# A change to a kernel

A Trainium2 kernel in raw Bass. Each change is traced through the code before it is run; then its result is given, and at the end why.

## The inputs

The reference program's inputs, by name, type and shape:

~~~text
x: float32 [16, 128, 256]
ctx_2048: float32 [16, 128, 256]
L0_attn_wq: float32 [256, 256]
L0_attn_wk: float32 [256, 256]
L0_attn_wv: float32 [256, 256]
L0_attn_wo: float32 [256, 256]
L0_attn_bern_u: float32 [1, 16]
L0_ffn_router_w: float32 [32, 256]
L0_ffn_e_bias: float32 [32]
L0_ffn_W_gate: float32 [32, 256, 128]
L0_ffn_W_up: float32 [32, 256, 128]
L0_ffn_W_down: float32 [32, 128, 256]
L0_ffn_shared_gate: float32 [256, 256]
L0_ffn_shared_up: float32 [256, 256]
L0_ffn_shared_down: float32 [256, 256]
L1_attn_W_key: float32 [64, 256]
L1_attn_W_value: float32 [64, 256]
L1_attn_W_output: float32 [256, 64]
L1_attn_W_shift: float32 [256, 256]
L1_attn_gate: float32 [256]
L1_attn_time_decay: float32 [64]
L1_attn_time_first: float32 [64]
L1_attn_ln_gamma: float32 [256]
L1_attn_ln_beta: float32 [256]
L1_ffn_router_w: float32 [256, 8]
L1_ffn_gate_up_w: float32 [8, 256, 256]
L1_ffn_down_w: float32 [8, 128, 256]
L1_ffn_shared_gate_w: float32 [256, 128]
L1_ffn_shared_up_w: float32 [256, 128]
L1_ffn_shared_down_w: float32 [128, 256]
~~~

## The kernel

This version passes the check below. Parts that the changes do not touch are left out, as marked.

~~~python
from contextlib import ExitStack
import concourse.bass as bass
from concourse import mybir
F32 = mybir.dt.float32
I32 = mybir.dt.int32
U32 = mybir.dt.uint32
ALU = mybir.AluOpType
ACT = mybir.ActivationFunctionType
AX = mybir.AxisListType
NB, T, D = 16, 128, 256
KT = D // 128
EPS = 1e-5
# ... lines 13 to 20 left out
CONST_AT, CONST_COLS = {}, 0
# ... lines 22 to 68 left out
EX1, TOP1, I1 = 8, 2, 128
EXS = EX1 + 1
REGION1 = NB * T + T
TILES1 = NB * TOP1 + EX1 - 1
ROWS1 = EX1 * REGION1 + (EX1 - 1) * T
ROW1 = D + 1
def await_count(eng, sem, count):
    if isinstance(count, int) and count <= 0:
        return
    eng.wait_ge(sem, count)
# ... lines 79 to 86 left out
        self.sem, self.base, self.n = sem, 0, 0
    def did(self, ins):
        ins.then_inc(self.sem, 1)
        self.n += 1
# ... lines 91 to 94 left out
def pipeline(eng, step, head, unroll, last_phase, count=None, per_step=0, total=NB,
             past=0, per_turn=None, begun=0, between=None):
# ... lines 97 to 114 left out
        count.base, count.n = base + turns * n0, 0
# ... lines 116 to 119 left out
def decoder_kernel(nc, A, out):
    with ExitStack() as ctx:
        def keep(name, shape, dt=F32):
            return ctx.enter_context(nc.sbuf_tensor(name, shape, dt))
        def sem(name):
            return ctx.enter_context(nc.semaphore(name))
        bank = ctx.enter_context(nc.psum_tensor("bank", [128, 8, 512], F32))
# ... lines 127 to 130 left out
        rstd = keep("rstd", [128, NB])
# ... lines 132 to 134 left out
        def table(name, rows=128):
            at, width = CONST_AT[name]
            return const[0:rows, at:at + width]
# ... lines 138 to 144 left out
        dve_chain, act_chain = Count(sem("dve_done")), Count(sem("act_done"))
# ... lines 146 to 157 left out
        c_e = keep("c_e", [128, 2, 2, 4, 2 * D])
# ... lines 159 to 161 left out
        c_sq = c_q1[:, 0].rearrange("p o m -> p (o m)")
# ... lines 163 to 169 stand in the diff
            "sT_in_psum", "e_ready", "vT_ready", "pv_done", "inv_ready", "att_ready", "h_ready", "sqc_ready",
# ... lines 171 to 173 left out
        def sb(name, shape, dt=F32):
            return scope.enter_context(nc.sbuf_tensor(name, shape, dt))
# ... lines 176 to 182 left out
        ones = table("ones")
# ... lines 184 to 203 left out
        a_vp = sb("a_vp", [NK0, H0, 32])
# ... lines 205 to 234 left out
        wgu = sb("wgu", [128, EXS, KT, 2 * I0])
# ... lines 236 to 244 left out
        RG = 4
# ... lines 246 to 252 left out
        r_top = sb("r_top", [128, RG, 8])
        r_topi = sb("r_topi", [128, RG, 8], U32)
# ... lines 255 to 284 left out
        slots_zero, y_zero, y_used = sem("slots_zero"), sem("y_zero"), sem("y_used")
# ... lines 286 to 320 left out
        (f_loaded, f_pe, f_h_ready, f_hT_in_psum, f_hT_ready, f_shift_in_psum, f_xs_ready, f_var_ready,
         f_rstd_ready, f_z_ready, f_zT_in_psum, f_zT_ready, f_kv_in_psum, f_k_ready, f_wkvx_ready,
         f_state_ready, f_out_in_psum, f_gate_exp, f_setup) = (sem(x) for x in (
             "f_loaded", "f_pe", "f_h_ready", "f_hT_in_psum", "f_hT_ready", "f_shift_in_psum",
             "f_xs_ready", "f_var_ready", "f_rstd_ready", "f_z_ready", "f_zT_in_psum", "f_zT_ready",
# ... lines 326 to 353 stand in the diff
        o_y = both[:, 0:NB * TOP1 * D].rearrange("p (b k d) -> p b k d", b=NB, k=TOP1)
        l_sig = m_sig[:, :, :].rearrange("p a b -> p (a b)")
        l_hid = [r_t[:, :, :, :].rearrange("p a b c -> p (a b c)"), m_wdn[:, :, :].rearrange("p a b -> p (a b)")]
# ... lines 357 to 362 left out
        xp1_dram = nc.dram_tensor("xp1_dram", (ROWS1, ROW1), F32).ap()
# ... lines 364 to 374 left out
        def stats(dve, count, b, ready=None, way=0):
# ... lines 376 to 379 left out
        def stats_part(dve, count, b, part, ready=None, way=0):
# ... lines 381 to 389 left out
        def pool_rstd(pool, b, done, stats_of=None, ready=None):
            await_count(pool, stats_of or stats_ready, done + b + 1)
# ... lines 392 to 476 left out
        def attn_scalar(act):
            nc.scalar.preload_act_table_set("natural_log_exp_and_others")
            count = act_chain
            def step(n, u, uses):
# ... lines 481 to 492 left out
                if live(n, 0):
# ... lines 494 to 496 left out
                    nc.scalar.copy(a_hT[:, p0], src).then_inc(a_hT_ready, 1)
                    nc.scalar.copy(a_hTk[:, p0, :, 0:SINK], src[:, :, 0:SINK]).then_inc(a_hT_ready, 1)
                    nc.scalar.copy(a_hTk[:, p0, :, SINK:NK0], src[:, :, REC0:T]).then_inc(a_hT_ready, 1)
                if live(n, 3):
                    act.wait_ge(a_s_shifted, n - 2)
                    nc.scalar.activation(a_p[:, p1], a_p[:, p1], ACT.Exp,
                                         scale=HD0 ** -0.5).then_inc(a_p_ready, 1)
                if live(n, 1):
                    act.wait_ge(a_qkv_in_psum, n)
                    await_count(act, a_vp_ready, 2 * (n - VBUF))
                    nc.scalar.copy(a_v[:, (u - 1) % VBUF, :], bank[0:NK0, 2, 0:D]).then_inc(a_v_ready, 1)
                if live(n, 5):
# ... lines 509 to 512 left out
                    nc.scalar.activation(a_inv[:, :], a_inv[:, :], ACT.Exp,
                                         scale=-1.0).then_inc(a_inv_ready, 1)
            pipeline(act, step, 8, 4, 5, count, 1)
        def attn_vector(dve):
            count = dve_chain
            def step(n, u, uses):
# ... lines 519 to 525 left out
                if live(n, 0):
                    dve.wait_ge(rstd_ready, n + 1)
                    await_count(dve, a_hT_in_psum, n - 1)
                    nc.vector.tensor_scalar(a_h[:, p0, :], x_sb[:, n, :], moments[:, n, 0:1],
                                            rstd[:, bass.ds(n, 1)], ALU.subtract, ALU.mult).then_inc(a_h_ready, 1)
# ... lines 531 to 553 left out
                if live(n, 3):
# ... lines 555 to 559 left out
                    nc.vector.tensor_tensor(
                        a_p[:, p1].rearrange("p (b h) k -> p b h k", b=4), s_bank,
                        a_max[:, :].rearrange("p (b h) -> p b h", b=4).unsqueeze(3)
                        .to_broadcast([128, 4, 4, NK0]), ALU.subtract).then_inc(a_s_shifted, 1)
# ... lines 564 to 581 left out
                if live(n, 1):
# ... lines 583 to 587 left out
                    half = HD0 // 2
# ... lines 589 to 593 left out
                    count.did(nc.vector.tensor_tensor(
                        a_cos[:, :].rearrange("p (h c) -> p h c", h=heads), raw,
                        rope_cos.unsqueeze(1).to_broadcast([128, heads, HD0]), ALU.mult))
                    count.sync(dve)
                    nc.vector.tensor_tensor(a_qk[:, p1, :], a_cos[:, :], a_rot[:, :],
                                            ALU.add).then_inc(a_qk_ready, 1)
# ... lines 600 to 606 stand in the diff
                        nc.vector.tensor_tensor(
                            a_vp[:, :, :].rearrange("p (j o) c -> p j o c", o=2)[
# ... lines 609 to 655 left out
        def cross0_tensor(pe, done):
# ... lines 657 to 716 left out
            pe.wait_ge(pad_ready, 3)
            for t in range(NB + 3):
# ... lines 719 to 722 left out
                if t >= 3:
                    pe.wait_ge(S["vT_ready"], 2 * (t - 2))
                    pe.wait_ge(S["e_ready"], HX * (t - 3) + 4)
                    if t == 3:
                        pe.wait_ge(x_ready, done)
# ... lines 728 to 741 left out
        def exps(act, b, c, banks, par, scale):
            for j in range(4):
# ... lines 744 to 746 left out
                nc.scalar.activation(c_e[:, b % 2, par, j, :], bank[:, banks[j], :], ACT.Exp,
                                     scale=scale).then_inc(cross["e_ready"], 1)
# ... lines 749 to 752 left out
        def inverse(act):
            act_chain.sync(act)
            nc.scalar.activation(c_inv[:, :], c_inv[:, :], ACT.Exp, scale=-1.0).then_inc(cross["inv_ready"], 1)
        def cross0_scalar(act):
            S = cross
            for t in range(NB + 4):
                if t >= 4:
                    inverse_log(act, t - 4, 0)
                if 1 <= t <= NB:
                    act.wait_ge(S["mT_in_psum"], t)
                    await_count(act, S["q1_ready"], t - 1)
# ... lines 764 to 769 stand in the diff
        def attend(dve, b, c, pv, done):
            dve.wait_ge(cross["inv_ready"], c + 1)
            await_count(dve, x_ready, done + b)
            nc.vector.tensor_tensor(c_att[:, :], bank[:, pv, 0:D], c_inv[:, :],
                                    ALU.mult).then_inc(cross["att_ready"], 1)
        def cross0_vector(dve, done):
            S, count = cross, dve_chain
            def row_max(t, par, j):
                dve.wait_ge(S["s_in_psum"], HX * t + 4 * par + j + 1)
                if par == 0 and j == 0:
                    dve.wait_ge(pad_ready, 3)
                    await_count(dve, S["mT_in_psum"], t - 1)
                at = parity_rows(par, j)
# ... lines 783 to 786 left out
            for t in range(NB + 4):
                b = t - 4
                for par in range(2):
                    for j in range(4):
# ... lines 791 to 794 left out
                        if b >= 0 and par == 1 and j < 3:
                            if j == 0:
                                dve.wait_ge(x_ready, done + b + 1)
# ... lines 798 to 813 left out
        def cross0_prepare(pool, b):
# ... lines 815 to 819 left out
            for par in range(2):
                nc.gpsimd.tensor_scalar(
                    c_k[:, b % 4, par, :], c_ctx[:, b % 2, :], table("parity")[:, par:par + 1],
                    table("one_row")[:, par:par + 1], ALU.mult, ALU.add).then_inc(S["k_ready"], 1)
# ... lines 824 to 836 left out
        def cross0_gpsimd(pool, rdone):
            S = cross
            for t in range(NB + 5):
                if 1 <= t <= NB:
# ... lines 841 to 843 left out
                    nc.gpsimd.tensor_tensor(
                        c_q1[:, (t - 1) % 2].rearrange("p o m -> p (o m)"),
                        c_qm[:, (t - 1) % 2].rearrange("p o m -> p (o m)"), c_mx[:, :],
                        ALU.subtract).then_inc(S["q1_ready"], 1)
# ... lines 848 to 886 left out
        def cross1_tensor(pe, done):
            S = cross
            def scores_T(t, par):
# ... lines 890 to 893 left out
                for half in range(2):
                    for j in range(4):
# ... lines 896 to 906 left out
                        mm = nc.tensor.matmul(
                            bank[:, ring1(t, 5 * par + j), half * D:half * D + D],
                            head_rows(c_kn[:, b % 2, half * 128:half * 128 + 128], j),
                            head_rows(c_qn[:, b % 2, par, :], j), start=True, stop=True,
                            tile_position=(32 * j, 0))
                        if half == 1:
                            mm.then_inc(S["sT_in_psum"], 1)
            pe.wait_ge(f_xs_ready, NB)
            pe.wait_ge(f_wkvx_ready, NB)
# ... lines 916 to 922 stand in the diff
                    scores_T(t, 0)
                if t < NB:
# ... lines 925 to 927 left out
                    nc.tensor.matmul(bank[:, ring1(t, 4), :], table("group_ones"), c_sq[:, :],
                                     start=True, stop=True).then_inc(S["ss_in_psum"], 1)
                if 3 <= t < NB + 3:
                    pe.wait_ge(S["vT_ready"], 2 * (NB + t - 2))
                    pe.wait_ge(S["e_ready"], HX * (NB + t - 3) + 4)
                    if t == 3:
                        pe.wait_ge(x_ready, done)
# ... lines 935 to 963 stand in the diff
                    act.wait_ge(S["ss_ready"], t)
# ... lines 965 to 967 left out
                if 1 <= t <= NB:
                    count.sync(act)
                    nc.scalar.activation(c_ss[:, :], c_ss[:, :], ACT.Exp,
                                         scale=-0.5).then_inc(S["inv_norm"], 1)
# ... lines 972 to 975 left out
                if 7 <= t < NB + 7:
# ... lines 977 to 989 stand in the diff
                    await_count(dve, S["unit_ready"], 3 * (t - 1))
                    nc.vector.tensor_scalar(
                        c_h[:, t % 2, :], x_sb[:, t, :], moments[:, t, 0:1], rstd[:, t:t + 1],
                        ALU.subtract, ALU.mult).then_inc(S["h_ready"], 1)
# ... lines 994 to 997 left out
                if 1 <= t <= NB:
# ... lines 999 to 1003 left out
                    for par in range(2):
                        nc.vector.scalar_tensor_tensor(
                            c_qn[:, p1, par, :], c_h[:, p1, :], table("parity")[:, par:par + 1],
# ... lines 1007 to 1011 left out
                                            ALU.max).then_inc(S["ss_ready"], 1)
# ... lines 1013 to 1037 stand in the diff
                    nc.gpsimd.tensor_copy(rows1[:, :, :, D], table("back_to1").rearrange("p (b k) -> p b k", k=TOP1)
                                          ).then_inc(back_to_ready, 1)
# ... lines 1040 to 1049 left out
                    residual(pool, t - 4, NB + t - 4)
                if 2 <= t < NB + 2:
# ... lines 1052 to 1061 stand in the diff
                    load_context(sp, t, NB + t, (cross["unit_ready"], 3 * (t - 1)))
                if t >= 1:
                    load_contextT(sp, t - 1, NB + t - 1)
        def shared_tensor(pe, done):
            def step(n, u, uses):
# ... lines 1067 to 1094 left out
                if live(n, 2):
                    pe.wait_ge(m_hidT_ready, n - 1)
                    await_count(pe, x_ready, done + n - 2)
# ... lines 1098 to 1105 left out
                    nc.tensor.matmul(rank, table("before"), r_chosen[:, :, :], start=True, stop=False)
# ... lines 1107 to 1116 left out
        def shared_scalar(act, done):
            def step(n, u, uses):
                if live(n, 1):
                    act.wait_ge(m_gu_in_psum, n)
                    await_count(act, m_hid_ready, n - 2)
                    nc.scalar.activation(m_sig[:, (u - 1) % 2, :], bank[:, SGU[(u - 1) % 2], 0:SH0],
                                         ACT.Sigmoid).then_inc(m_sig_ready, 1)
# ... lines 1124 to 1134 left out
                if live(n, 0):
                    act.wait_ge(m_logit_in_psum, n + 1)
                    await_count(act, r_taken, uses(RG, RG))
                    nc.scalar.activation(r_score[:, u % RG, :], bank[:, 1, 0:EX0],
                                         ACT.Sigmoid).then_inc(m_s_ready, 1)
# ... lines 1140 to 1142 left out
        def shared_vector(dve, done):
# ... lines 1144 to 1227 left out
            def step(n, u, uses):
                nonlocal experts
                if live(n, 0):
                    dve.wait_ge(rstd_ready, done + n + 1)
                    nc.vector.tensor_scalar(
                        rows[:, n, 0:D], x_sb[:, n, :], moments[:, n, 0:1],
                        rstd[:, bass.ds(n, 1)], ALU.subtract, ALU.mult).then_inc(m_h_ready, 1)
# ... lines 1235 to 1256 left out
            seq(nc.vector.memset(r_seen[:, :], 0.0))
# ... lines 1258 to 1264 stand in the diff
                    pool.wait_ge(m_slot_ready, b // RG + 1)
                    pool.wait_ge(m_h_ready, b + RG)
                for k in range(TOP0):
                    pool.indirect_dma_start(
                        out=xp_dram, out_offset=bass.IndirectOffsetOnAxis(ap=m_slot[:, b, k:k + 1], axis=0),
# ... lines 1270 to 1303 left out
        def expert_scalar(act):
            def step(n, u, uses):
# ... lines 1306 to 1310 left out
                if live(n, 2, EX0):
                    act.wait_ge(d_hidT_in_psum, n - 1)
                    await_count(act, d_y_in_psum, n - 3)
                    nc.scalar.copy(d_hidT[:, u % 2, :], bank[:, 2, 0:CAP]).then_inc(d_hidT_ready, 1)
                if live(n, 1, EX0):
                    act.wait_ge(d_gu_in_psum, n)
                    await_count(act, d_hid_ready, n - 1)
                    nc.scalar.activation(d_sig[:, :], bank[0:CAP, GU[(u - 1) % 2], 0:I0],
                                         ACT.Sigmoid).then_inc(d_sig_ready, 1)
# ... lines 1320 to 1432 left out
        def shift_scalar(act, done):
            count = act_chain
            def step(n, u, uses):
                p0, p1 = u % 2, (u - 1) % 2
                if live(n, 4):
# ... lines 1438 to 1440 left out
                    count.did(nc.scalar.activation(e, bank[0:NS, KV[p0], 0:T], ACT.Exp, bias=f_bias[:, 2:3],
                                                   scale=-1.0))
# ... lines 1443 to 1453 left out
                if live(n, 1):
# ... lines 1455 to 1457 left out
                    half = T // 2
                    nc.scalar.copy(f_hT[:, p1, :, 0:half], src[:, :, half:T]).then_inc(f_hT_ready, 1)
                    nc.scalar.copy(f_hT[:, p1, :, half:T], src[:, :, 0:half]).then_inc(f_hT_ready, 1)
            nc.scalar.preload_act_table_set("natural_log_exp_and_others")
            act.wait_ge(x_ready, done)
# ... lines 1463 to 1470 left out
            nc.scalar.activation(gate, gate, ACT.Exp, scale=-1.0).then_inc(f_gate_exp, 1)
# ... lines 1472 to 1474 left out
        def shift_vector(dve, done, rdone):
            count = dve_chain
            def step(n, u, uses):
                p0, p1 = u % 2, (u - 1) % 2
                if live(n, 3):
                    dve.wait_ge(f_rstd_ready, n - 2)
                    await_count(dve, f_zT_in_psum, n - 3)
                    nc.vector.tensor_scalar(
                        f_z[:, :], f_xs[:, p1, :], f_mom[:, p1, 0:1], f_rstd[:, p1:p1 + 1],
                        ALU.subtract, ALU.mult).then_inc(f_z_ready, 1)
                if live(n, 1):
                    dve.wait_ge(collect_rstd, n)
                    await_count(dve, f_hT_in_psum, n - 2)
                    nc.vector.tensor_scalar(
                        f_h[:, p1, :], x_sb[:, n - 1, :], moments[:, n - 1, 0:1],
                        rstd[:, bass.ds(n - 1, 1)], ALU.subtract, ALU.mult).then_inc(f_h_ready, 1)
# ... lines 1491 to 1524 left out
                if live(n, 5) and not live(n, 0):
                    dve.wait_ge(x_ready, done + n - 4)
                    stats(dve, count, n - 5)
                if live(n, 0):
                    dve.wait_ge(y_in[u % GB], 16 * uses(0, GB))
                    beside = live(n, 5)
                    for k in range(TOP0):
# ... lines 1532 to 1539 left out
                        if beside and k < 3:
                            if k == 0:
                                dve.wait_ge(x_ready, done + n - 4)
# ... lines 1543 to 1573 left out
                    pool_rstd(pool, n, 0, collect_stats, collect_rstd)
# ... lines 1575 to 1581 stand in the diff
        def route_logits(pe, r):
            pe.wait_ge(l_hT_ready, r + 1)
            for t in range(KT):
                mm = nc.tensor.matmul(bank[:, 3, D:D + EX1], l_hT[:, t, r, :], l_wr[:, t, :],
                                      start=(t == 0), stop=(t == KT - 1))
# ... lines 1587 to 1609 stand in the diff
            pe.wait_ge(l_hid_ready, g + 1)
            for q in range(2 * g, 2 * g + 2):
                await_count(pe, x_ready, done + 2 * (q - 1))
                for i in range(2):
                    b = 2 * (q % 2) + i
                    mm = nc.tensor.matmul(bank[:, (2, 5)[q % 2], i * D:i * D + D], l_hid[g % 2][:, b * T:b * T + T],
                                          wdn[:, EX1, :], start=True, stop=True)
                mm.then_inc(l_out_in_psum, 1)
        def keep_hT(act, r):
            act.wait_ge(l_hT_in_psum, r + 1)
            nc.scalar.copy(l_hT[:, :, r, :], bank[:, 3, 0:D].rearrange("p (t c) -> p t c", t=KT)
# ... lines 1621 to 1640 stand in the diff
            nc.vector.tensor_scalar(l_h[:, r % 2, :], x_sb[:, r, :], moments[:, r, 0:1], rstd[:, r:r + 1],
# ... lines 1642 to 1696 stand in the diff
            count.did(nc.vector.tensor_reduce(l_all[:, :], l_chosen[:, :, :].rearrange("p b e -> p e b"), AX.X,
# ... lines 1698 to 1707 stand in the diff
            else:
                ins.then_inc(l_seen_ready, 1)
        def shared_hidden(dve, g):
# ... lines 1711 to 1719 stand in the diff
            nc.vector.tensor_tensor(x_sb[:, 2 * q:2 * q + 2, :].rearrange("p b d -> p (b d)"), bank[:, (2, 5)[q % 2], :],
                                    x_sb[:, 2 * q:2 * q + 2, :].rearrange("p b d -> p (b d)"),
                                    ALU.add).then_inc(x_ready, 2)
        def plan_vector(dve):
            count = dve_chain
            tt, stt = nc.vector.tensor_tensor, nc.vector.scalar_tensor_tensor
# ... lines 1726 to 1734 stand in the diff
            seq(nc.vector.tensor_tensor_scan(l_tiles[:, 1, :], ones[:, 0:EX1], l_tiles[:, 0, :], 0.0,
                                             ALU.mult, ALU.add))
            seq(tt(l_past[:, :, :], table("tile").unsqueeze(2).to_broadcast([128, TILES1, EX1]),
                   l_tiles[:, 1, :].unsqueeze(1).to_broadcast([128, TILES1, EX1]), ALU.is_ge))
            seq(nc.vector.tensor_reduce(l_of[:, 0, :], l_past[:, :, :], AX.X, ALU.add))
            nc.vector.tensor_copy(l_expert[:, :], l_of[:, 0, :]).then_inc(l_plan_ready, 1)
            seq(tt(l_past[:, :, :], l_past[:, :, :],
                   l_tiles[:, 0, :].unsqueeze(1).to_broadcast([128, TILES1, EX1]), ALU.mult))
            seq(nc.vector.tensor_reduce(l_of[:, 1, :], l_past[:, :, :], AX.X, ALU.add))
            seq(stt(l_of[:, 1, :], l_of[:, 1, :], -float(T), table("tile_row"), ALU.mult, ALU.add))
# ... lines 1745 to 1751 stand in the diff
                    expert[n] = pe.value_load(l_expert[0:1, n:n + 1], min_val=0, max_val=EX1)
# ... lines 1753 to 1782 left out
        def tile_scalar(act):
            for n in range(TILES1 + 3):
# ... lines 1785 to 1790 left out
                if live(n, 1, TILES1):
                    act.wait_ge(d_gu_in_psum, c)
                    act.wait_ge(d_hid_ready, c - 2)
                    nc.scalar.activation(t_sig[:, (c - 1) % 2, :], bank[:, 6 + (c - 1) % 2, 0:I1],
                                         ACT.Sigmoid).then_inc(d_sig_ready, 1)
# ... lines 1796 to 1825 left out
        def combine_vector(dve, done):
            dve.wait_ge(x_ready, done)
            for q in range(NB // 2):
                dve.wait_ge(ring_in[q], 32 * EX0 // RING + 16)
                for k in range(TOP1):
                    if k:
                        dve_chain.sync(dve)
                    ins = nc.vector.tensor_tensor(x_sb[:, 2 * q:2 * q + 2, :], o_y[:, 2 * q:2 * q + 2, k, :],
                                                  x_sb[:, 2 * q:2 * q + 2, :], ALU.add)
                    if k < TOP1 - 1:
# ... lines 1836 to 1842 stand in the diff
                    out=xp1_dram, out_offset=bass.IndirectOffsetOnAxis(ap=l_slot[:, b, k:k + 1], axis=0),
                    in_=rows1[:, b, k, :], in_offset=None, bounds_check=ROWS1 - 1,
                    oob_is_err=False).then_inc(l_sent, 16)
        def tile_gpsimd(pool):
            for n in range(TILES1):
# ... lines 1848 to 1851 left out
                pool.indirect_dma_start(
                    out=back1_dram, out_offset=bass.IndirectOffsetOnAxis(ap=t_to[:, n % YBUF:n % YBUF + 1], axis=0),
# ... lines 1854 to 1867 stand in the diff
                sp.wait_ge(d_to_ready, c - XBUF + 1)
                first = sp.value_load(l_row[0:1, n:n + 1], min_val=0, max_val=ROWS1 - T)
                sp.dma_start(d_x[:, c % XBUF, 0:ROW1],
                             xp1_dram[bass.ds(first, T), :]).then_inc(d_x_in[c % XBUF], 16)
# ... lines 1872 to 1884 left out
        def load_router_inputs(sp):
            for t, name in ((m_wr, "routerT"), (m_wgu, "shared_guT"), (m_wdn, "shared_downT")):
# ... lines 1887 to 1900 stand in the diff
        def load_back(sp, b):
# ... lines 1902 to 1907 left out
        def load_shift_inputs(sp):
# ... lines 1909 to 1911 left out
            sp.dma_start(f_gate[:, 0, :], A["gate"].to_broadcast([128, D])).then_inc(f_loaded, 16)
# ... lines 1913 to 1945 left out
        def _(pool):
            nc.gpsimd.memset(minus_half[:, :], -0.5).then_inc(const_ready, 1)
            nc.gpsimd.memset(zero_eps[:, 0:1], 0.0).then_inc(const_ready, 1)
# ... lines 1949 to 1955 stand in the diff
            pool.wait_ge(pad_ready, 3)
# ... lines 1957 to 1967 left out
        def _(sp):
# ... lines 1969 to 1972 left out
                sp.dma_start(t, A[name].rearrange("(t p) o -> p t o", p=128)).then_inc(w_loaded, 16)
# ... lines 1974 to 1979 stand in the diff
            expert_sync(sp)
# ... lines 1981 to 1983 left out
            sp.dma_start(l_wr[:, :, :], A["router1"].rearrange("(t p) o -> p t o", p=128)
                         ).then_inc(l_loaded, 16)
            for t in range(KT):
                sp.dma_start(wgu[:, 0:EX1, t, :],
                             A["gate_up"][:, t * 128:(t + 1) * 128, :].rearrange("e p i -> p e i")
                             ).then_inc(l_loaded, 16)
            sp.dma_start(wgu[:, EX1], A["shared1_gu"].rearrange("(t p) i -> p t i", p=128)
                         ).then_inc(l_loaded, 16)
            sp.dma_start(wdn[:, 0:EX1, :], A["down"].rearrange("e p o -> p e o")).then_inc(l_loaded, 16)
            sp.dma_start(wdn[:, EX1, :], A["shared1_down"]).then_inc(l_loaded, 16)
# ... lines 1994 to 2036 left out
~~~

## The check

Each version is built for the chip and then run in the instruction-level simulator with its race detector on. The run must end, and the outputs must be finite and agree with the reference within bounds. A version can fail by a data race, a semaphore race, a deadlock, NaN or inf, wrong values, a read of memory that it has not written, or a refusal by the build. The simulator fills memory that was never written with NaN and refuses most reads of bytes that still belong to an earlier tile.

## Change 1, to the kernel above

~~~diff
--- before.py
+++ after.py
@@ -163,7 +163,7 @@
         c_ss = c_q1[:, 1].rearrange("p o m -> p (o m)")
         c_qn = c_k[:, 2:4]
         c_kn = c_k[:, 1]
-        pad_ready = sem("pad_ready")
+        pad_ready, a_vp_zero = sem("pad_ready"), sem("a_vp_zero")
         cross = {k: [sem(f"c_{k}{i}") for i in range(m)] for k, m in (("ctx_in", 2), ("vT_in", 2))}
         cross |= {k: sem(f"c_{k}") for k in (
             "k_ready", "qm_ready", "s_in_psum", "max_ready", "mT_in_psum", "mx_ready", "q1_ready",
@@ -326,28 +326,28 @@
              "f_kv_in_psum", "f_k_ready", "f_wkvx_ready", "f_state_ready", "f_out_in_psum", "f_gate_exp",
              "f_setup"))
         l_wr = sb("l_wr", [128, KT, EX1])
+        LG = 2
         XT, HIDT = (3, 4), (5, 2)
-        l_ranks = bank[:, 3, D + 32:D + 32 + RG * EX1].rearrange("p (b e) -> p b e", e=EX1)
+        l_ranks = bank[:, 3, D + 32:D + 32 + LG * EX1].rearrange("p (b e) -> p b e", e=EX1)
         l_totals = bank[:, 3, D + 16:D + 16 + EX1]
         l_h = m_hc
         l_hT = h_all[:, :, :].rearrange("p (t b) c -> p t (b c)", t=KT).rearrange("p t (b c) -> p t b c", b=NB)
         spare = c_max[:, :, :, :, :].rearrange("p a b c d -> p (a b c d)")
-        l_logit = spare[:, 0:64].rearrange("p (a b c) -> p a b c", a=2, b=RG)
-        l_prob = spare[:, 64:72].rearrange("p (b c) -> p b c", b=RG)
-        l_scale = spare[:, 72:80].rearrange("p (b c) -> p b c", b=RG)
-        l_pick = spare[:, 88:96].rearrange("p (b c) -> p b c", b=RG)
-        l_rank = spare[:, 96:104].rearrange("p (b c) -> p b c", b=RG)
+        l_logit = spare[:, 0:16 * LG].rearrange("p (a b c) -> p a b c", a=2, b=LG)
+        l_prob = spare[:, 64:64 + 2 * LG].rearrange("p (b c) -> p b c", b=LG)
+        l_scale = spare[:, 72:72 + 2 * LG].rearrange("p (b c) -> p b c", b=LG)
+        l_pick = spare[:, 88:88 + 2 * LG].rearrange("p (b c) -> p b c", b=LG)
+        l_rank = spare[:, 96:96 + 2 * LG].rearrange("p (b c) -> p b c", b=LG)
         l_tiles = spare[:, 104:120].rearrange("p (a b) -> p a b", a=2)
-        l_hot = spare[:, 128:192].rearrange("p (a b c) -> p a b c", a=RG, b=TOP1)
-        l_t = spare[:, 192:256].rearrange("p (a b c) -> p a b c", a=RG, b=TOP1)
+        l_hot = spare[:, 128:128 + 16 * LG].rearrange("p (a b c) -> p a b c", a=LG, b=TOP1)
+        l_t = spare[:, 192:192 + 16 * LG].rearrange("p (a b c) -> p a b c", a=LG, b=TOP1)
         l_over = spare[:, 256:384].rearrange("p (a b) -> p a b", a=EX1)
         l_past = spare[:, 384:696].rearrange("p (a b) -> p a b", a=TILES1)
         l_of = spare[:, 696:774].rearrange("p (a b) -> p a b", a=2)
-        l_chosen = spare[:, 774:806].rearrange("p (a b) -> p a b", a=RG)
+        l_chosen = spare[:, 774:774 + 8 * LG].rearrange("p (a b) -> p a b", a=LG)
         l_seen = sb("l_seen", [128, EX1])
         l_all = sb("l_all", [128, EX1])
         l_slot = sb("l_slot", [128, NB, TOP1], U32)
-        l_fill = sb("l_fill", [128, EX1], I32)
         l_expert = sb("l_expert", [128, TILES1], I32)
         l_row = sb("l_row", [128, TILES1], I32)
         rows1 = both[:, 0:NB * TOP1 * ROW1].rearrange("p (b k d) -> p b k d", b=NB, k=TOP1)
@@ -600,7 +600,7 @@
                 if live(n, 4):
                     count.sync(dve)
                     await_count(dve, a_o_in_psum, n - 4)
-                    dve.wait_ge(pad_ready, 1)
+                    dve.wait_ge(a_vp_zero, 1)
                     for odd in range(2):
                         pick = [x.rearrange("p (j o c) -> p j o c", o=2, c=HD0)[:, :, odd, :]
                                 for x in (a_add[:, :], a_v[:, u % VBUF, :])]
@@ -764,6 +764,8 @@
                     nc.scalar.copy(c_mx[:, :], bank[:, ring0(t - 1, 16), :]).then_inc(S["mx_ready"], 1)
                 if t >= 4:
                     inverse(act)
+                if t == 2:
+                    act.wait_ge(slots_zero, 16 * 9)
                 if 2 <= t < NB + 2:
                     for par in range(2):
                         exps(act, t - 2, t - 2, [ring0(t, 4 + 8 * par + j) for j in range(4)], par, DX ** -0.5)
@@ -916,7 +918,7 @@
             pe.wait_ge(f_hT_ready, 2 * NB)
             pe.wait_ge(f_zT_ready, NB)
             pe.wait_ge(l_loaded, 16 * 6)
-            for t in range(NB + 12):
+            for t in range(NB + 9):
                 if 7 <= t < NB + 7:
                     turn_rows(pe, t - 7)
                 if 2 <= t < NB + 2:
@@ -935,29 +937,32 @@
                     pe.wait_ge(S["att_ready"], NB + t - 3)
                     weigh(pe, t - 3, 0, 0, 4)
                     weigh(pe, t - 3, 0, 1, 4)
-                if t >= NB + 3 and (t - NB - 3) % 2 == 0 and t < NB + 11:
-                    shared_gate_up(pe, (t - NB - 3) // 2)
+                if t == NB + 3:
+                    shared_gate_up(pe, 0)
                 if 7 <= t < NB + 7:
                     route_logits(pe, t - 7)
+                if t == NB + 6:
+                    shared_gate_up(pe, 1)
                 if 2 <= t < NB + 2:
                     scores_T(t, 1)
-                if t >= 12 and t % RG == 0 and t < NB + 12:
-                    rank_rows(pe, t // RG - 3)
+                if chosen_at(t, 8):
+                    rank_rows(pe, (t - 8) // LG - 1)
                 if 3 <= t < NB + 3:
                     pe.wait_ge(S["e_ready"], HX * (NB + t - 3) + 8)
                     weigh(pe, t - 3, 1, 0, 4)
                     weigh(pe, t - 3, 1, 1, 4).then_inc(S["pv_done"], 1)
-                if t == NB + 9:
-                    count_rows(pe)
-                if t >= NB + 4 and (t - NB - 4) % 2 == 0:
-                    shared_down(pe, (t - NB - 4) // 2, done + NB)
+            count_rows(pe)
+            for g in range(NB // RG):
+                shared_down(pe, g, done + NB)
+                if g + 2 < NB // RG:
+                    shared_gate_up(pe, g + 2)
         def cross1_scalar(act):
             S, count = cross, act_chain
-            for t in range(NB + 11):
+            for t in range(NB + 9):
                 if t == NB + 4:
                     nc.scalar.preload_act_table(ACT.Sigmoid)
-                if t >= 12 and t % RG == 0:
-                    pick_probs(act, t // RG - 3)
+                if chosen_at(t, 8):
+                    pick_probs(act, (t - 8) // LG - 1)
                 if 4 <= t < NB + 4:
                     inverse_log(act, NB + t - 4, 4)
                 if 1 <= t <= NB:
@@ -977,13 +982,15 @@
                     keep_logits(act, t - 7)
                 if 2 <= t < NB + 2:
                     exps(act, t - 2, NB + t - 2, [ring1(t, 5 + j) for j in range(4)], 1, 5.0)
-                if t >= NB + 4 and (t - NB - 4) % 2 == 0:
-                    shared_sigmoid(act, (t - NB - 4) // 2)
+                if t in (NB + 4, NB + 7):
+                    shared_sigmoid(act, (t - NB - 4) // 3)
+            for g in range(2, NB // RG):
+                shared_sigmoid(act, g)
         def cross1_vector(dve, done, rdone):
             S, count = cross, dve_chain
             count.did(nc.vector.memset(l_seen[:, :], 0.0))
             count.sync(dve)
-            for t in range(NB + 13):
+            for t in range(NB + LG + 8):
                 b = t - 4 if t < NB + 4 else -1
                 if t < NB:
                     dve.wait_ge(rstd_ready, rdone + t + 1)
@@ -1013,25 +1020,24 @@
                 if b >= 0:
                     dve.wait_ge(x_ready, done + b + 1)
                     stats(dve, count, b)
-                if 13 <= t:
-                    weighted_rows(dve, t - 13)
-                if t >= 11 and t % RG == 3 and t < NB + 11:
-                    top_picks(dve, t // RG - 2)
-                if t >= 12 and t % RG == 0 and t < NB + 12:
-                    row_scales(dve, t // RG - 3)
-                    row_slots(dve, t // RG - 3)
-                if t >= NB + 4 and (t - NB - 4) % 2 == 0 and t < NB + 12:
-                    shared_hidden(dve, (t - NB - 4) // 2)
-                if t >= NB + 5 and (t - NB - 5) % 2 == 0 and t < NB + 11:
-                    shared_add(dve, t - NB - 5)
-                    shared_add(dve, t - NB - 4)
-                if t == NB + 9:
-                    plan_vector(dve)
-            for q in range(NB // 2 - 2, NB // 2):
-                shared_add(dve, q)
+                if chosen_at(t, 7):
+                    top_picks(dve, (t - 7) // LG - 1)
+                if chosen_at(t, 8):
+                    row_scales(dve, (t - 8) // LG - 1)
+                    row_slots(dve, (t - 8) // LG - 1)
+                if t >= LG + 8:
+                    weighted_rows(dve, t - LG - 8)
+                if t in (NB + 4, NB + 7):
+                    shared_hidden(dve, (t - NB - 4) // 3)
+            plan_vector(dve)
+            for g in range(NB // RG):
+                shared_add(dve, 2 * g)
+                shared_add(dve, 2 * g + 1)
+                if g + 2 < NB // RG:
+                    shared_hidden(dve, g + 2)
         def cross1_gpsimd(pool, rdone):
             S = cross
-            for t in range(NB + 14):
+            for t in range(NB + LG + 9):
                 if t == 2:
                     pool.wait_ge(y_used, NB)
                     pool.wait_ge(rows_sent, 16 * NB * TOP0)
@@ -1052,10 +1058,11 @@
                     weights_padded(pool, t - 2, NB + t - 2)
                 if 5 <= t < NB + 5:
                     pool_rstd(pool, t - 5, rdone + NB)
-                if t == 13:
+                if t == LG + 9:
                     pool.wait_ge(back_to_ready, 2)
-                if 14 <= t < NB + 14:
-                    send_rows(pool, t - 14)
+                    pool.wait_ge(slots_zero, 16 * 14)
+                if t >= LG + 9:
+                    send_rows(pool, t - LG - 9)
         def cross1_sync(sp):
             for t in range(NB + 1):
                 if t < NB:
@@ -1258,7 +1265,7 @@
             for n in range(NB + RG):
                 step(n, n, buffer_uses(n))
         def dispatch_gpsimd(pool):
-            pool.wait_ge(slots_zero, 16 * 6)
+            pool.wait_ge(slots_zero, 16 * 14)
             pool.wait_ge(back_to_ready, 1)
             for b in range(NB):
                 if b % RG == 0:
@@ -1575,7 +1582,7 @@
         def turn_rows(pe, r):
             pe.wait_ge(l_h_ready, r + 1)
             await_count(pe, l_logit_ready, r)
-            await_count(pe, l_slot_ready, (r - 2) // RG)
+            await_count(pe, l_slot_ready, (r - 2) // LG)
             for t in range(KT):
                 mm = nc.tensor.transpose(bank[:, 3, t * T:(t + 1) * T], l_h[:, r % 2, t * 128:(t + 1) * 128], ident)
             mm.then_inc(l_hT_in_psum, 1)
@@ -1587,23 +1594,23 @@
             mm.then_inc(l_logit_in_psum, 1)
         def rank_rows(pe, g):
             pe.wait_ge(l_hot_ready, g + 1)
-            pe.wait_ge(l_logit_ready, min(RG * g + 6, NB))
+            pe.wait_ge(l_logit_ready, min(LG * g + LG + 2, NB))
             nc.tensor.matmul(l_ranks, table("before"), l_chosen[:, :, :], start=True, stop=False)
-            for b in range(RG - 1):
-                nc.tensor.matmul(l_ranks[:, b + 1:RG, :], ones,
-                                 l_chosen[:, b:b + 1, :].to_broadcast([128, RG - 1 - b, EX1]),
+            for b in range(LG - 1):
+                nc.tensor.matmul(l_ranks[:, b + 1:LG, :], ones,
+                                 l_chosen[:, b:b + 1, :].to_broadcast([128, LG - 1 - b, EX1]),
                                  start=False, stop=False)
-            nc.tensor.matmul(l_ranks, ones, l_seen[:, :].unsqueeze(1).to_broadcast([128, RG, EX1]),
+            nc.tensor.matmul(l_ranks, ones, l_seen[:, :].unsqueeze(1).to_broadcast([128, LG, EX1]),
                              start=False, stop=True).then_inc(l_rank_in_psum, 1)
         def count_rows(pe):
             pe.wait_ge(l_seen_ready, 1)
             nc.tensor.matmul(l_totals, ones, l_seen[:, :], start=True, stop=True).then_inc(l_rank_in_psum, 1)
         def shared_gate_up(pe, g):
             pe.wait_ge(l_hT_ready, RG * g + RG)
-            await_count(pe, l_hid_ready, g)
+            await_count(pe, l_hid_ready, g - 1)
             for half in range(2):
                 for t in range(KT):
-                    mm = nc.tensor.matmul(bank[:, half, :], wgu[:, EX1, t, half * I1:half * I1 + I1],
+                    mm = nc.tensor.matmul(bank[:, 6 * (g % 2) + half, :], wgu[:, EX1, t, half * I1:half * I1 + I1],
                                           l_hT[:, t, RG * g:RG * g + RG, :], start=(t == 0), stop=(t == KT - 1))
             mm.then_inc(l_gu_in_psum, 1)
         def shared_down(pe, g, done):
@@ -1621,20 +1628,24 @@
                            ).then_inc(l_hT_ready, 1)
         def keep_logits(act, r):
             act.wait_ge(l_logit_in_psum, r + 1)
-            await_count(act, l_hot_ready, r // RG - 1)
-            nc.scalar.copy(l_logit[:, r // RG % 2, r % RG, :], bank[:, 3, D:D + EX1]).then_inc(l_logit_ready, 1)
+            await_count(act, l_hot_ready, r // LG - 1)
+            nc.scalar.copy(l_logit[:, r // LG % 2, r % LG, :], bank[:, 3, D:D + EX1]).then_inc(l_logit_ready, 1)
+        def exp_probs(g):
+            return LG * g + LG + 8 < NB + 4
+        def chosen_at(t, lag):
+            return t >= LG + lag and (t - LG - lag) % LG == 0 and t <= NB + lag
         def pick_probs(act, g):
             act.wait_ge(l_top_ready, g + 1)
             await_count(act, l_scale_ready, g)
-            if g < 2:
-                nc.scalar.activation(l_prob[:, :, :], r_top[:, :, 0:TOP1], ACT.Exp, scale=-1.0
+            if exp_probs(g):
+                nc.scalar.activation(l_prob[:, :, :], r_top[:, 0:LG, 0:TOP1], ACT.Exp, scale=-1.0
                                      ).then_inc(l_prob_ready, 1)
             else:
-                nc.scalar.activation(l_prob[:, :, :], r_top[:, :, 0:TOP1], ACT.Sigmoid).then_inc(l_prob_ready, 1)
+                nc.scalar.activation(l_prob[:, :, :], r_top[:, 0:LG, 0:TOP1], ACT.Sigmoid).then_inc(l_prob_ready, 1)
         def shared_sigmoid(act, g):
             act.wait_ge(l_gu_in_psum, g + 1)
             await_count(act, l_hid_ready, g)
-            nc.scalar.activation(l_sig[:, :], bank[:, 0, :], ACT.Sigmoid).then_inc(l_sig_ready, 1)
+            nc.scalar.activation(l_sig[:, :], bank[:, 6 * (g % 2), :], ACT.Sigmoid).then_inc(l_sig_ready, 1)
         def row_norm(dve, r, rdone):
             dve.wait_ge(rstd_ready, rdone + r + 1)
             await_count(dve, l_hT_in_psum, r - 1)
@@ -1642,55 +1653,55 @@
                                     ALU.subtract, ALU.mult).then_inc(l_h_ready, 1)
         def top_picks(dve, g):
             count = dve_chain
-            dve.wait_ge(l_logit_ready, RG * g + RG)
+            dve.wait_ge(l_logit_ready, LG * g + LG)
             await_count(dve, l_prob_ready, g)
             logit = l_logit[:, g % 2]
-            for b in range(RG):
+            for b in range(LG):
                 ins = nc.vector.max(r_top[:, b, :], logit[:, b, :])
-                if b < RG - 1:
+                if b < LG - 1:
                     count.did(ins)
             ins.then_inc(l_top_ready, 1)
             count.sync(dve)
             dve.wait_ge(l_top_ready, g + 1)
-            for b in range(RG):
+            for b in range(LG):
                 if b == 0:
                     hold(dve)
                 count.did(nc.vector.max_index(r_topi[:, b, :], r_top[:, b, :], logit[:, b, :]))
             count.sync(dve)
-            count.did(nc.vector.tensor_copy(l_pick[:, :, :], r_topi[:, :, 0:TOP1]))
+            count.did(nc.vector.tensor_copy(l_pick[:, :, :], r_topi[:, 0:LG, 0:TOP1]))
             count.sync(dve)
             await_count(dve, l_rank_in_psum, g)
             count.did(nc.vector.tensor_tensor(
-                l_hot[:, :, :, :], table("iota32")[:, 0:EX1].unsqueeze(1).unsqueeze(2).to_broadcast([128, RG, TOP1, EX1]),
-                l_pick[:, :, :].unsqueeze(3).to_broadcast([128, RG, TOP1, EX1]), ALU.is_equal))
+                l_hot[:, :, :, :], table("iota32")[:, 0:EX1].unsqueeze(1).unsqueeze(2).to_broadcast([128, LG, TOP1, EX1]),
+                l_pick[:, :, :].unsqueeze(3).to_broadcast([128, LG, TOP1, EX1]), ALU.is_equal))
             count.sync(dve)
             nc.vector.tensor_tensor(l_chosen[:, :, :], l_hot[:, :, 0, :], l_hot[:, :, 1, :],
                                     ALU.add).then_inc(l_hot_ready, 1)
         def row_scales(dve, g):
-            count, b0 = dve_chain, RG * g
+            count, b0 = dve_chain, LG * g
             dve.wait_ge(l_prob_ready, g + 1)
-            if g < 2:
+            if exp_probs(g):
                 count.did(nc.vector.tensor_scalar(l_prob[:, :, :], l_prob[:, :, :], 1.0, None, ALU.add))
                 count.sync(dve)
                 count.did(nc.vector.reciprocal(l_prob[:, :, :], l_prob[:, :, :]))
                 count.sync(dve)
-            await_count(dve, l_row_ready, TOP1 * RG * g)
+            await_count(dve, l_row_ready, TOP1 * LG * g)
             nc.vector.tensor_tensor(
-                l_scale[:, :, :], l_prob[:, :, :], rstd[:, b0:b0 + RG].unsqueeze(2).to_broadcast([128, RG, TOP1]),
+                l_scale[:, :, :], l_prob[:, :, :], rstd[:, b0:b0 + LG].unsqueeze(2).to_broadcast([128, LG, TOP1]),
                 ALU.mult).then_inc(l_scale_ready, 1)
         def weighted_rows(dve, b):
-            dve.wait_ge(l_scale_ready, b // RG + 1)
+            dve.wait_ge(l_scale_ready, b // LG + 1)
             if b == 0:
                 dve.wait_ge(back_to_ready, 2)
             for k in range(TOP1):
                 nc.vector.tensor_scalar(rows1[:, b, k, 0:D], x_sb[:, b, :], moments[:, b, 0:1],
-                                        l_scale[:, b % RG, k:k + 1], ALU.subtract,
+                                        l_scale[:, b % LG, k:k + 1], ALU.subtract,
                                         ALU.mult).then_inc(l_row_ready, 1)
         def row_slots(dve, g):
             count = dve_chain
             dve.wait_ge(l_rank_in_psum, g + 1)
             count.did(nc.vector.tensor_tensor(
-                l_t[:, :, :, :], l_hot[:, :, :, :], l_ranks.unsqueeze(2).to_broadcast([128, RG, TOP1, EX1]),
+                l_t[:, :, :, :], l_hot[:, :, :, :], l_ranks.unsqueeze(2).to_broadcast([128, LG, TOP1, EX1]),
                 ALU.mult))
             count.sync(dve)
             count.did(nc.vector.tensor_reduce(l_rank[:, :, :], l_t[:, :, :, :], AX.X, ALU.add))
@@ -1698,10 +1709,10 @@
                                               ALU.add))
             count.sync(dve)
             nc.vector.scalar_tensor_tensor(
-                l_slot[:, RG * g:RG * g + RG, :], l_pick[:, :, :], float(REGION1), l_rank[:, :, :],
+                l_slot[:, LG * g:LG * g + LG, :], l_pick[:, :, :], float(REGION1), l_rank[:, :, :],
                 ALU.mult, ALU.add).then_inc(l_slot_ready, 1)
             ins = nc.vector.tensor_tensor(l_seen[:, :], l_seen[:, :], l_all[:, :], ALU.add)
-            if RG * g + RG < NB:
+            if LG * g + LG < NB:
                 count.did(ins)
                 count.sync(dve)
                 dve.wait_ge(l_slot_ready, g + 1)
@@ -1711,9 +1722,9 @@
             count = dve_chain
             dve.wait_ge(l_sig_ready, g + 1)
             await_count(dve, l_out_in_psum, 2 * (g - 1))
-            count.did(nc.vector.tensor_tensor(l_sig[:, :], bank[:, 0, :], l_sig[:, :], ALU.mult))
+            count.did(nc.vector.tensor_tensor(l_sig[:, :], bank[:, 6 * (g % 2), :], l_sig[:, :], ALU.mult))
             count.sync(dve)
-            nc.vector.tensor_tensor(l_hid[g % 2], bank[:, 1, :], l_sig[:, :], ALU.mult).then_inc(l_hid_ready, 1)
+            nc.vector.tensor_tensor(l_hid[g % 2], bank[:, 6 * (g % 2) + 1, :], l_sig[:, :], ALU.mult).then_inc(l_hid_ready, 1)
         def shared_add(dve, q):
             dve.wait_ge(l_out_in_psum, q + 1)
             dve.wait_ge(l_row_ready, TOP1 * (2 * q + 2))
@@ -1726,9 +1737,7 @@
             def seq(ins):
                 count.did(ins)
                 count.sync(dve)
-            dve.wait_ge(l_rank_in_psum, NB // RG + 1)
-            stt(l_fill[:, :], table("iota32")[:, 0:EX1], float(REGION1), l_totals, ALU.mult, ALU.add
-                ).then_inc(l_plan_ready, 1)
+            dve.wait_ge(l_rank_in_psum, NB // LG + 1)
             seq(tt(l_over[:, :, :], l_totals.unsqueeze(2).to_broadcast([128, EX1, NB]),
                    table("tile_row")[:, 0:NB].unsqueeze(1).to_broadcast([128, EX1, NB]), ALU.is_gt))
             seq(nc.vector.tensor_reduce(l_tiles[:, 0, :], l_over[:, :, :], AX.X, ALU.add))
@@ -1745,7 +1754,7 @@
             stt(l_row[:, :], l_of[:, 0, :], float(REGION1), l_of[:, 1, :], ALU.mult, ALU.add
                 ).then_inc(l_plan_ready, 1)
         def tile_tensor(pe):
-            pe.wait_ge(l_plan_ready, 2)
+            pe.wait_ge(l_plan_ready, 1)
             expert = {}
             def chosen(n):
                 if n < TILES1:
@@ -1836,7 +1845,7 @@
                         dve_chain.did(ins)
                 ins.then_inc(x_ready, 2)
         def send_rows(pool, b):
-            pool.wait_ge(l_slot_ready, b // RG + 1)
+            pool.wait_ge(l_slot_ready, b // LG + 1)
             for k in range(TOP1):
                 pool.wait_ge(l_row_ready, TOP1 * b + k + 1)
                 pool.indirect_dma_start(
@@ -1854,14 +1863,8 @@
                     in_=t_y[:, n % YBUF, :], in_offset=None, bounds_check=TOP1 * NB * T - 1,
                     oob_is_err=False).then_inc(t_sent[n % 4], 16)
         def moe1_sync(sp):
-            sp.wait_ge(l_plan_ready, 1)
-            for e in range(EX1):
-                first = sp.value_load(l_fill[0:1, e:e + 1], min_val=0, max_val=EX1 * REGION1)
-                sp.dma_start(xp1_dram[bass.ds(first, T), :],
-                             xp1_dram[EX1 * REGION1:EX1 * REGION1 + T, :]).then_inc(l_loaded, 16)
-            sp.wait_ge(l_loaded, 16 * (6 + EX1))
             sp.wait_ge(l_sent, 16 * NB * TOP1)
-            sp.wait_ge(l_plan_ready, 3)
+            sp.wait_ge(l_plan_ready, 2)
             for n in range(TILES1):
                 c = EX0 + n
                 sp.wait_ge(d_xT_in_psum, c - XBUF + 1)
@@ -1887,14 +1890,20 @@
                 sp.dma_start(t[:, :, :], A[name].rearrange("(t p) o -> p t o", p=128)
                              ).then_inc(m_w_loaded, 16)
             sp.dma_start(m_bias[:, :], A["e_bias"].to_broadcast([128, EX0])).then_inc(m_w_loaded, 16)
+        def zero_regions(sp):
+            sp.wait_ge(pad_ready, 1)
+            flat = xp1_dram[:, :].rearrange("r d -> (r d)").rearrange("(p n) -> p n", p=128)
+            zero = c_e[:, 0].rearrange("p a b c -> p (a b c)")
+            for at in range(0, ROWS1 * ROW1 // 128, 4096):
+                width = min(4096, ROWS1 * ROW1 // 128 - at)
+                sp.dma_start(flat[:, at:at + width], zero[:, 0:width]).then_inc(slots_zero, 16)
         def zero_slots(sp):
             sp.wait_ge(y_zero, 1)
+            sp.wait_ge(slots_zero, 16 * 9)
             zero = g_y[:, :, :, :].rearrange("p b k d -> p (b k d)")
             for i in range(5):
                 sp.dma_start(xp_dram[i * 512:(i + 1) * 512, :].rearrange("(p r) d -> p (r d)", p=128),
                              zero[:, 0:4 * ROW]).then_inc(slots_zero, 16)
-            sp.dma_start(xp1_dram[EX1 * REGION1:ROWS1, :].rearrange("(p r) d -> p (r d)", p=128),
-                         zero[:, 0:(EX1 - 1) * ROW1]).then_inc(slots_zero, 16)
         def zero_back(sp, b):
             sp.dma_start(back_dram[b * 512:(b + 1) * 512, :].rearrange("(p r) d -> p (r d)", p=128),
                          g_y[:, b % GB].rearrange("p k d -> p (k d)")).then_inc(back_zero, 16)
@@ -1949,7 +1958,8 @@
             nc.gpsimd.memset(zero_eps[:, 1:2], EPS).then_inc(const_ready, 1)
             pool.wait_ge(const_ready, 3)
             attn_gpsimd(pool)
-            nc.gpsimd.memset(a_vp[:, :, :], 0.0).then_inc(pad_ready, 1)
+            nc.gpsimd.memset(a_vp[:, :, :], 0.0).then_inc(a_vp_zero, 1)
+            nc.gpsimd.memset(c_e[:, 0], 0.0).then_inc(pad_ready, 1)
             nc.gpsimd.memset(c_vT[:, :, :, :, :], 0.0).then_inc(pad_ready, 1)
             pool.wait_ge(pad_ready, 2)
             nc.gpsimd.memset(c_max[:, :, :, :, :], 0.0).then_inc(pad_ready, 1)
@@ -1974,6 +1984,7 @@
             sp.dma_start(bern[:, 0, :], A["bern_u"].to_broadcast([NK0, H0])).then_inc(w_loaded, 16)
             for q in range(1, 4):
                 load_x(sp, q)
+            zero_regions(sp)
             cross0_sync(sp)
             for e in range(RING):
                 load_expert(sp, e, e)
~~~

### Trace

1. The hunks in diff order.
 - Semaphore `a_vp_zero` is added.
 - `LG = 2` replaces `RG` in the `l_*` views of `spare` and `l_ranks`, and `l_fill` goes.
 - DVE attention waits on `a_vp_zero`.
 - ACT cross0 waits `slots_zero` 16*9 at t == 2.
 - cross1 on PE, ACT, DVE and Pool gets new trip counts, and on PE, ACT and DVE `chosen_at`. Shared gate/up, sigmoid and hidden of groups 0 and 1 run inside, those of 2 and 3 and every down and add after.
 - `dispatch_gpsimd` waits 16*14.
 - `turn_rows`, `rank_rows`, `keep_logits`, `top_picks`, `row_scales`, `row_slots`, `weighted_rows` and `send_rows` use `LG`.
 - Shared gate/up uses banks 0,1 or 6,7.
 - `plan_vector` loses the fill, and plan waits drop by one.
 - `moe1_sync` loses its zero copies.
 - `zero_regions` is added, `zero_slots` shrinks, and Pool memsets `c_e[:, 0]`.

2. Extent of `zero_regions`. REGION1 = 2176 and ROWS1 = 8*2176 + 7*128 = 18304. ROWS1*257/128 = 143*257 = 36751 columns. Steps of 4096 give eight full pieces and one of 3983, so nine DMAs. The source `c_e[:, 0]` holds 2*4*512 = 4096 columns. Then 9 + 5 = 14, matching `16 * 14`. All of xp1_dram is covered.

3. Does anything overwrite `c_e[:, 0]` while the DMAs read it? `exps` for b = 0 writes it at t == 2, directly after `act.wait_ge(slots_zero, 16 * 9)`. Could the five `zero_slots` DMAs help meet 144 early? They are issued after `sp.wait_ge(slots_zero, 16 * 9)`, so no. The Trainium skill's DMA page says only the full count means that all data landed, and 144 is all nine. The memset is ordered before the DMAs by `sp.wait_ge(pad_ready, 1)`, the first of the Pool increments. The `c_vT` memset increments the same semaphore later on the same engine; can it stand in for the first? The skill's GPSIMD page warns that cores may run ahead into the next Pool instruction, but an instruction completes only when all eight cores are done. Each core takes them in order, so the second cannot complete before the first.

4. Can the SP wait close a cycle? SP has issued `load_x` for q = 1..3 before `zero_regions`. `pad_ready` comes from Pool after `attn_gpsimd` and the `a_vp` memset, the place where the old first `pad_ready` stood. ACT's wait needs SP and Pool and, through `attn_gpsimd`, DVE's statistics of `x_sb`, none of which waits for ACT. The call site of `zero_slots` is left out. The printed SP body has `zero_regions` ahead of `cross0_sync`, so no printed line puts it earlier.

5. Pad counts. Old: a_vp, c_vT, c_max. New: c_e 1, c_vT 2, c_max 3. `pe.wait_ge(pad_ready, 3)` still means the last. The DVE consumer of `a_vp` moved to `a_vp_zero` >= 1.

6. Views. l_logit 0:32 = 2*2*8; l_prob 64:68; l_scale 72:76; l_pick 88:92; l_rank 96:100; l_hot 128:160; l_t 192:224; l_chosen 774:790. Each is a subrange of its old one. `r_top` stays RG deep and is read at `0:LG`. Broadcasts agree: for b = 0, `l_ranks[:, 1:2]` against [128,1,8].

7. Schedule. `chosen_at(t, 7)` is true at t = 9, 11, ..., 23, g = 0..7; lag 8 gives t = 10, ..., 24, g = 0..7. PE and ACT loops end at t = 24, which reaches g = 7. DVE ends at t = 25, `weighted_rows(15)`. Pool ends at t = 26, `send_rows(15)`, one step after DVE as before.

8. Bank 3. At PE t = 10, `rank_rows(0)` waits l_logit_ready 4, and route_logits(3) precedes it in the same t. Middle: g = 3, t = 16, wait 10, row 9 just routed. g = 6: t = 22, wait 16, row 15. Could `turn_rows` then write while DVE reads ranks? At t = 11, r = 4 waits l_slot_ready (4-2)//2 = 1. Generally r = 4+2g waits g+1. For g = 6 no turn follows, but rank_rows(7) waits l_hot_ready 8, which DVE raises at t = 23 after row_slots(6). `count_rows` waits l_seen_ready, after the last rank read. Every bank 3 access across engines stays ordered.

9. Reuse of small tiles. `keep_logits(4)` writes parity 0 after l_hot_ready 1, so group 0's max and max_index have read it. `top_picks(g)` awaits l_prob_ready g before r_top and l_rank_in_psum g before l_hot and l_chosen. `pick_probs(g)` awaits l_scale_ready g. `row_scales(1)` at t = 12 awaits l_row_ready 4; rows 0 and 1 were written at t = 10, 11. At g = 7 it needs 28, rows 0..13, done by t = 23.

10. Does moving `weighted_rows` behind `row_scales` break the scale? At t = 10, row 0 needs scale 1, just issued; at t = 12, row 2 needs 2. Both are waited through `b // LG + 1`.

11. Exp or sigmoid. `exp_probs(g)`: 2g+10 < 20, so g <= 4, last at t = 18. The Sigmoid preload is at t = 20, ahead of pick_probs(5). ACT and DVE use the same predicate.

12. Shared groups. PE issues gate_up(0) at t = 19 into banks 0,1 and gate_up(1) at t = 22 into banks 6,7. Are 6,7 still read by attention? At t = 22 route_logits(15) has waited l_hT_ready 16, which descends from row_norm(15), and so from the last attend and the exponentials. That holds whichever banks `ring1` picks. gate_up(2) awaits l_hid_ready 1, the read of 0,1 by group 0. gate_up(3) awaits 2, the read of 6,7 by group 1.

13. A cycle after the loops? PE: count_rows, down(0), gate_up(2), down(1), gate_up(3), down(2), down(3). DVE: plan (l_rank_in_psum 8+1 = 9), add 0, add 1, hidden(2), add 2, add 3, hidden(3), adds 4 to 7. down(1) with q = 2 needs base+2 from add 0, and q = 3 needs base+4 from add 1. hidden(2) needs l_out 2 and sigmoid(2), both available after down(0) and gate_up(2). hidden(3) needs l_out 4, given by down(1). down(2) needs l_hid_ready 3. It closes. ACT's `l_sig` reuse waits l_hid_ready g.

14. Plan. Increments are now l_expert 1 and l_row 2; PE waits 1, SP waits 2. Does tile work overwrite bank 3 before `l_totals` is read? Its only printed read, l_over, precedes l_expert. Tile banks 6,7 are rewritten after down(3), which waits l_hid_ready 4, the final hidden read.

15. Removed fill. Partial tiles read zeros after the scattered rows, supplied by the whole-table clear. At least 32 tiles are used, so an idle tile starts at most at 17408 + 6*128 = 18176 = ROWS1 - T. The zero row is what the fill copied, column D included. Scatter against clear: Pool waits `slots_zero` 16*14 at t = 11, before send_rows(0). SP reads after l_sent 16*32.

16. `l_loaded` is 16*6 for PE, with six loads printed: l_wr, two wgu, shared gu, two wdn. SBUF shrinks by l_fill. The total of semaphores cannot be formed.

17. Weighing. No fault is met in the printed lines. The riskiest new access is the DMA read of `c_e[:, 0]` against `exps`, closed by `act.wait_ge(slots_zero, 16 * 9)`; next are banks 6,7 at t = 22, closed by the l_hT_ready chain. What remains is unprinted: aliases of `c_e` and the place of `zero_slots`. The forecast is a pass.

Verdict before the run: it passes the check (chance of passing: 82 in 100).

### Result

The version passed the check. It also gave the right result on a Trainium2 chip.

## Why change 1 passed

A near version deadlocked:

~~~text
DeadlockException: Deadlock detected!
simulate(): machine quiescent with 21 timeline(s) still parked — deadlock:
  core 0 I-12998: parked on SemWait { wait: SyncWait { sync_type: semaphore, id: 244, ant_name: Some("l_scale_ready"), wait_mode: sem_ge_imm, wait_value: Some(8), wait_reg: None }, receive_overhead_ns: 7 }
  core 0 I-14806: parked on SemWait { wait: SyncWait { sync_type: semaphore, id: 248, ant_name: Some("l_slot_ready"), wait_mode: sem_ge_imm, wait_value: Some(8), wait_reg: None }, receive_overhead_ns: 8 }
[cut]
~~~

From that version to this one:

~~~diff
--- before.py
+++ after.py
@@ -1634,5 +1634,5 @@
             return LG * g + LG + 8 < NB + 4
         def chosen_at(t, lag):
-            return t >= LG + lag and (t - LG - lag) % LG == 0 and t < NB + lag
+            return t >= LG + lag and (t - LG - lag) % LG == 0 and t <= NB + lag
         def pick_probs(act, g):
             act.wait_ge(l_top_ready, g + 1)
~~~

The easiest place to break is the last pair of rows: `chosen_at` must admit g = 7 on PE, ACT and DVE. The line that keeps it right is `return t >= LG + lag and (t - LG - lag) % LG == 0 and t <= NB + lag`. With LG = 2 and NB = 16, lag 8 fires at t = 10, 12, ..., 24, and lag 7 at t = 9, 11, ..., 23: eight groups each. The loops reach those trips: PE and ACT end at t = 24, DVE at 25.

The near version has `t < NB + lag`. Lag 8 then ends at t = 22 and lag 7 at t = 21, so g = 7 is never picked, ranked, scaled or given slots. `l_scale_ready` and `l_slot_ready` stop at 7. The message shows both waits parked at 8. `weighted_rows(14)` waits for `b // LG + 1` = 8 on `l_scale_ready`, and `send_rows(14)` waits for 8 on `l_slot_ready`. The message prints neither instruction, but the semaphore names and the value fit these calls.

The deciding rule comes from the code and is confirmed by the message: where each increment adds 1, as on `l_scale_ready` and `l_slot_ready`, a wait for value 8 needs eight increments. The kernel before the change needed `t < NB + 12` for a group at t = 12, 16, 20, 24, which reaches the last of its four groups.

The trace in hindsight. The forecast was right. Step 7 decided it: it ran `chosen_at` to t = 23 and t = 24, found g = 0..7 for both lags, and set these against the ends of all four loops. Step 4 rested on the left-out call site of `zero_slots`, and step 12 on the left-out `ring1`, though its argument does not need the bank numbers. Step 16 could form no total of semaphores; the build settles that. The simulator pass settles the aliases of `c_e` and the place of `zero_slots` for the race detector. The separate chip run gave the right result.

To carry over. When a change alters the group size of a software pipeline and rewrites its trip test, run the test to the last group for every lag, and compare the sum of the increments with the largest value that any consumer waits for.
